# Masked state-space convolution, residual, dense layer and per-batch low-rank adapters

A Trainium2 kernel in raw Bass, and a series of changes to it. Each change is traced through the code, then its result is given.

The vector, scalar and pool engines build each head's convolution kernel in five groups, and the tensor engine multiplies the group factors; high and low parts go to `k_pad` in DRAM. For each of 32 heads, SP loads a shifted `strip` into one of four slots, the tensor engine convolves it with the split input in `xp`, and the vector engine masks the result into `z_all`. A second phase runs 32 tiles of four batch rows: `x_t` plus `z_all` is split again, the tensor engine applies the gathered adapter rows `ag`, the base weight with identity added, and the gathered `b_hl` rows, which reuse half 0 of `strip`. All engines run their own programs and are ordered against each other only by counting semaphores such as `conv_done`, `h_done` and `y_done`, with slots taken modulo `XS`, `TS`, `BS` and `OS`.

## The inputs

The reference program's inputs, by name, type and shape:

~~~text
x: float32 [128, 32, 512]
itok_B_78_3631: int32 [128]
itok_B_6_15: int32 [128]
L0_cond_log_dt: float32 [32]
L0_cond_C: float32 [32, 64, 2]
L0_cond_log_A_real: float32 [32, 64]
L0_cond_A_imag: float32 [32, 64]
L0_cond_D: float32 [32]
L1_cond_base_weight: float32 [512, 512]
L1_cond_base_bias: float32 [512]
L1_cond_lora_A_w: float32 [32, 16, 512]
L1_cond_lora_B_w: float32 [32, 512, 16]
~~~

## The kernel

This version passes the check below.

~~~python
import math
from contextlib import ExitStack
import concourse.bass as bass
from concourse import mybir
F32 = mybir.dt.float32
F32R = mybir.dt.float32r
I32 = mybir.dt.int32
ALU = mybir.AluOpType
ACT = mybir.ActivationFunctionType
P = 128
NB, NH, L = 128, 32, 512
NS = 64
LC = L // P
AD, R = 32, 16
NA, NC = 16, 32
NL = NA + NC
BT = P // NH
NT = NB // BT
BR = BT * R
PAD = P + L
assert NA * NC == L and 2 * NS == P and 2 * BR == P
INV_2PI = 1 / (2 * math.pi)
TWO_PI_HI = 6.28125
TWO_PI_LO = 2 * math.pi - TWO_PI_HI
TURN = 6.283185
SMALL_TURN = 6.283184
ROUND = 1.5 * 2.0 ** 23
LOG2_E = 1 / math.log(2)
LN2_HI = 0.693359375
LN2_LO = math.log(2) - LN2_HI
GROUPS = ((0, 4), (4, 8), (8, 16), (16, 24), (24, 32))
G = 8
NG = len(GROUPS)
XS = 4
ZS = 4
KS = 2
XP = 2
XT = 4
TS = 2
BS = XS
OS = XS
AHEAD = 6
EARLY = NH - 2
NW = 4
PRE = 10
X_AT = {4: 10, 6: 11, 8: 12, 10: 13, 12: 14, 14: 15}
B_AT, A_AT, W_AT = 4, 8, 12
SPLIT_B, SPLIT_A, SPLIT_W = 7, 11, 18
K_AFTER = {2: 0, 3: 7, 4: 14}
STEPS_AT = {3: (4, 5, 6, 7, 8, 9), 4: (11, 12, 13, 14, 15, 16)}
QA = 2
BC = AD * R // NW
assert BC == P and NW == LC == XT and EARLY % XS == TS
def build(nc, x_conv, x_tile, params, table, d_row, length, ids_all, w_t, bias, a_t, b_rows, row_of, out):
    ctx = ExitStack()
    with ctx:
        def sb(name, shape, dt=F32):
            return ctx.enter_context(nc.sbuf_tensor(name, shape, dt))
        def pb(name, shape):
            return ctx.enter_context(nc.psum_tensor(name, shape, F32))
        def sem(name):
            return ctx.enter_context(nc.semaphore(name))
        k_pad = nc.dram_tensor("k_pad", (NH, 2, PAD), F32, kind="Internal").ap()
        b_tab = nc.dram_tensor("b_tab", (2 * AD * R, L), F32, kind="Internal").ap()
        par = sb("par", [P, 7, NH])
        tab = sb("tab", [P, NL + 2])
        dt = sb("dt", [P, NH])
        ea = sb("ea", [P, NH])
        zr = sb("zr", [P, NH])
        zi = sb("zi", [P, NH])
        th = sb("th", [P, NH])
        ez = sb("ez", [P, 3, NH])
        ex = sb("ex", [P, 4, NH])
        ex_i = sb("ex_i", [P, NH], I32)
        an = sb("an", [P, 2, NH])
        cs_x = sb("cs_x", [P, 2, NH])
        cs = sb("cs", [P, 2, NH])
        cs_m = sb("cs_m", [P, 4, NH])
        ct = sb("ct", [P, 2, NH])
        sm = sb("sm", [P, 8, NH])
        mag = sb("mag", [P, NH, NL])
        uu = sb("uu", [P, G, NA + NL])
        vv = sb("vv", [P, G, NA + NL])
        xx = sb("xx", [P, G, NA + NL])
        sines = sb("sines", [P, G, NA + NL])
        gg = sb("gg", [P, KS, G, NA])
        g2 = sb("g2", [P, G, NA])
        ee = sb("ee", [P, KS, G, NC])
        k_sb = sb("k_sb", [NA, KS, G, 2, NC], F32R)
        d_sb = sb("d_sb", [1, NH])
        row0 = sb("row0", [1, NA])
        zero = sb("zero", [2 * NH, P])
        len_sb = sb("len_sb", [P, NB], I32)
        mask = sb("mask", [P, LC, NB])
        pos = mask[:, :, :].bitcast(I32)
        strip = sb("strip", [P, XS, 2, L], F32R)
        xp = sb("xp", [P, XS, LC, 2, P], F32R)
        z_all = sb("z_all", [P, NH, LC, NB])
        w_sb = sb("w_sb", [P, LC, L])
        w_hi = sb("w_hi", [P, LC, L], F32R)
        w_lo = sb("w_lo", [P, LC, L], F32R)
        eye = sb("eye", [P, P])
        a_raw = sb("a_raw", [P, AD, LC * R])
        a_hl = sb("a_hl", [P, AD, 2, LC * R], F32R)
        ids = sb("ids", [P, NB + NT], I32)
        id_f = sb("id_f", [P, 2, NB + NT])
        row_c = sb("row_c", [P, 1])
        b_now = sb("b_now", [P, BS], I32)
        b_idx = sb("b_idx", [P, NT], I32)
        ag = sb("ag", [P, TS, LC, 2, BT, R], F32R)
        own = sb("own", [BR, NH, BT])
        bias_sb = sb("bias_sb", [P, L])
        x_t = sb("x_t", [P, XT, L])
        h_b = sb("h_b", [BR, TS, 2 * P])
        h_s = sb("h_s", [BR, TS, 2 * P])
        h_m = sb("h_m", [BR, TS, P])
        h_hi = sb("h_hi", [P, TS, P], F32R)
        h_lo = sb("h_lo", [P, TS, P], F32R)
        b_hl = strip[:, :, 0, :]
        o_sb = a_raw[:, :, :].rearrange("p a k -> p (a k)").rearrange("p (s l) -> p s l", s=OS)
        k_ps = pb("k_ps", [P, KS, L])
        z_ps = pb("z_ps", [P, ZS, L])
        y_ps = pb("y_ps", [P, TS, L])
        h_ps = z_ps
        par_in, table_in, d_in, len_in, ids_in = (sem(n) for n in ("par_in", "table_in", "d_in", "len_in", "ids_in"))
        w_in, a_in, b_in, bias_in, row_in = (sem(n) for n in ("w_in", "a_in", "b_in", "bias_in", "row_in"))
        x_landed = [sem(f"x_landed{n}") for n in range(NH // XP)]
        strip_landed = [sem(f"strip_landed{s}") for s in range(XS)]
        xt_landed = [sem(f"xt_landed{s}") for s in range(XT)]
        b_landed = [sem(f"b_landed{s}") for s in range(BS)]
        stored = [sem(f"stored{s}") for s in range(OS)]
        tab_hi_stored, tab_lo_stored = sem("tab_hi_stored"), sem("tab_lo_stored")
        k_stored, pad_stored = sem("k_stored"), sem("pad_stored")
        pool_step, dve_step = sem("pool_step"), sem("dve_step")
        pos_ready, zeroed, eye_ready, own_ready = (sem(n) for n in ("pos_ready", "zeroed", "eye_ready", "own_ready"))
        ea_ready, zr_ready, th_ready, den_ready, m_ready, rec_ready = (
            sem(n) for n in ("ea_ready", "zr_ready", "th_ready", "den_ready", "m_ready", "rec_ready"))
        scaled, exponents, mags, angle_ready, cs_ready, phased = (
            sem(n) for n in ("scaled", "exponents", "mags", "angle_ready", "cs_ready", "phased"))
        reduced, sines_ready, factors, k_done, k_hi_done, k_lo_done = (
            sem(n) for n in ("reduced", "sines_ready", "factors", "k_done", "k_hi_done", "k_lo_done"))
        conv_done, z_masked = sem("conv_done"), sem("z_masked")
        x1_done, x1_early, xhi_early, xlo_early = (sem(n) for n in ("x1_done", "x1_early", "xhi_early", "xlo_early"))
        xc_hi_done, xc_lo_done = sem("xc_hi_done"), sem("xc_lo_done")
        w_eye, w_hi_done, w_split = sem("w_eye"), sem("w_hi_done"), sem("w_split")
        a_hi_done, a_split, ids_ready = sem("a_hi_done"), sem("a_split"), sem("ids_ready")
        gathered, act_gathered, idx_ready, idx_copied = (
            sem(n) for n in ("gathered", "act_gathered", "idx_ready", "idx_copied"))
        xhi_done, xlo_done, tab_hi, tab_lo = sem("xhi_done"), sem("xlo_done"), sem("tab_hi"), sem("tab_lo")
        h_done, hb_done, hs_done, h2_done, hm_done, hhi_done, hlo_done = (
            sem(n) for n in ("h_done", "hb_done", "hs_done", "h2_done", "hm_done", "hhi_done", "hlo_done"))
        base_done, y_done, o_done = sem("base_done"), sem("y_done"), sem("o_done")
        def in_chunks(a):
            return a.rearrange("p (c n) -> p c n", c=LC)
        def z_rows(t, h0=0, h1=NH):
            return z_all[:, h0:h1, :, bass.ds(t * BT, BT)].rearrange("p h c b -> p c h b")
        def by_head(a, h0=0, h1=NH):
            return a.rearrange("p c (h b) -> p c h b", b=BT)[:, :, h0:h1, :]
        block = ctx.enter_context(nc.Block())
        @block.sync
        def _(sp):
            def load_x(n):
                sp.dma_start(z_all[:, n * XP:(n + 1) * XP, :, :].rearrange("p h c b -> p h (c b)"),
                             x_conv[:, n * XP:(n + 1) * XP, :]).then_inc(x_landed[n], 16)
            sp.dma_start(par[:, :, :], params).then_inc(par_in, 16)
            sp.dma_start(tab[:, :], table).then_inc(table_in, 16)
            load_x(0)
            load_x(1)
            sp.dma_start(d_sb[:, :], d_row).then_inc(d_in, 16)
            sp.wait_ge(zeroed, 1)
            sp.dma_start(k_pad[:, :, 0:P].rearrange("h e p -> (h e) p"), zero[:, :]).then_inc(pad_stored, 16)
            sp.dma_start(len_sb[:, :], length.to_broadcast((P, NB))).then_inc(len_in, 16)
            for n in range(2, PRE):
                sp.wait_ge(x_landed[n - 2], 16)
                load_x(n)
            def load_strip(h, s):
                src = bass.AP(tensor=k_pad.tensor, offset=k_pad.offset + 2 * h * PAD + 1,
                              ap=[[1, P], [PAD, 2], [1, L]])
                sp.dma_start(strip[:, s, :, :].bitcast(F32), src).then_inc(strip_landed[s], 16)
            sp.wait_ge(pad_stored, 16)
            for h in range(NH):
                for k, (h0, h1) in enumerate(GROUPS):
                    if h == h0:
                        sp.wait_ge(k_stored, 16 * (k + 1))
                if h >= XS:
                    sp.wait_ge(conv_done, h + 1 - XS)
                load_strip(h, h % XS)
                if h in X_AT:
                    load_x(X_AT[h])
                if h == 3:
                    sp.dma_start(ids[:, :], ids_all).then_inc(ids_in, 16)
                    sp.dma_start(row_c[:, :], row_of).then_inc(row_in, 16)
                if h == B_AT:
                    sp.dma_start(x_t[:, :, :], b_rows).then_inc(b_in, 16)
                if h == A_AT:
                    sp.dma_start(a_raw[:, :, :], a_t).then_inc(a_in, 16)
                if h == W_AT:
                    sp.dma_start(w_sb[:, :, :], w_t).then_inc(w_in, 16)
                    sp.dma_start(bias_sb[:, :], bias.to_broadcast((P, L))).then_inc(bias_in, 16)
                if h == 14:
                    sp.wait_ge(tab_hi, NW)
                    sp.dma_start(b_tab[0:AD * R, :].rearrange("(n p) l -> p n l", p=P),
                                 w_hi[:, :, :].bitcast(F32)).then_inc(tab_hi_stored, 16)
                if h == 16:
                    sp.wait_ge(tab_lo, NW)
                    sp.dma_start(b_tab[AD * R:2 * AD * R, :].rearrange("(n p) l -> p n l", p=P),
                                 w_lo[:, :, :].bitcast(F32)).then_inc(tab_lo_stored, 16)
            def load_x_tile(t, s):
                sp.dma_start(x_t[:, s, :], x_tile[t]).then_inc(xt_landed[s], 16)
            def store(t, s):
                sp.wait_ge(o_done, t + 1)
                rows_of = out.rearrange("(t b h) l -> t h b l", b=BT, h=NH)[bass.ds(t, 1), :, :, :]
                sp.dma_start(rows_of.rearrange("o h b l -> (o h) b l"), o_sb[:, s, :]).then_inc(stored[s], 16)
            def pass_tile(t, s):
                sp.wait_ge(xlo_done, t + (1 - XT))
                load_x_tile(t, s % XT)
                if not isinstance(t, int) or t >= AHEAD:
                    store(t - AHEAD, (s - AHEAD) % OS)
            for t in range(XT):
                load_x_tile(t, t)
            for t in range(XT, 2 * OS):
                pass_tile(t, t)
            with sp.Fori(2, NT // OS) as lap:
                for s in range(OS):
                    pass_tile(lap * OS + s, s)
            for t in range(NT - AHEAD, NT):
                store(t, t % OS)
            for s in range(OS):
                sp.wait_ge(stored[s], 16 * (NT // OS))
        @block.gpsimd
        def _(pool):
            steps = [0]
            def link(ins):
                steps[0] += 1
                ins.then_inc(pool_step, 1)
                pool.wait_ge(pool_step, steps[0])
            g = nc.gpsimd
            g.memset(zero[:, :], 0.0).then_inc(zeroed, 1)
            link(g.memset(row0[:, :], 0.0))
            g.memset(row0[:, 0:1], 1.0).then_inc(zeroed, 1)
            link(g.memset(eye[:, :], 0.0))
            g.affine_select(out=eye[:, :], in_=eye[:, :], compare_op=ALU.not_equal, fill=1.0,
                            base=0, pattern=[[-1, P]], channel_multiplier=1).then_inc(eye_ready, 1)
            pool.wait_ge(eye_ready, 1)
            ai = par[:, 1, :]
            def twice(a):
                return a.unsqueeze(1).to_broadcast((P, 2, NH))
            pool.wait_ge(par_in, 16)
            pool.wait_ge(table_in, 16)
            link(g.tensor_scalar(par[:, 3:5, :], par[:, 3:5, :], tab[:, NL:NL + 1], None, ALU.mult))
            link(g.tensor_tensor(sm[:, 1, :], ai, ai, ALU.mult))
            link(g.tensor_tensor(sm[:, 6:8, :], par[:, 4:6, :], twice(ai), ALU.mult))
            pool.wait_ge(ea_ready, 1)
            link(g.tensor_tensor(sm[:, 0, :], ea[:, :], ea[:, :], ALU.mult))
            link(g.tensor_tensor(sm[:, 2, :], sm[:, 0, :], sm[:, 1, :], ALU.add))
            g.tensor_scalar(sm[:, 2, :], sm[:, 2, :], 0.5, None, ALU.mult).then_inc(den_ready, 1)
            pool.wait_ge(den_ready, 1)
            link(g.tensor_tensor(sm[:, 4:6, :], par[:, 2:4, :], twice(ea[:, :]), ALU.mult))
            link(g.tensor_tensor(sm[:, 4, :], sm[:, 4, :], sm[:, 6, :], ALU.subtract))
            g.tensor_tensor(sm[:, 5, :], sm[:, 5, :], sm[:, 7, :], ALU.add).then_inc(m_ready, 1)
            pool.wait_ge(m_ready, 1)
            pool.wait_ge(rec_ready, 1)
            g.tensor_tensor(sm[:, 4:6, :], sm[:, 4:6, :], twice(sm[:, 3, :]), ALU.mult).then_inc(scaled, 1)
            pool.wait_ge(scaled, 1)
            g.iota(pos, pattern=[[P, LC], [0, NB]], base=0, channel_multiplier=1).then_inc(pos_ready, 1)
            link(g.memset(own[:, :, :], 1.0))
            link(g.affine_select(out=own[:, :, :], in_=own[:, :, :], compare_op=ALU.is_ge, fill=0.0, base=0,
                                 pattern=[[0, NH], [-R, BT]], channel_multiplier=1))
            g.affine_select(out=own[:, :, :], in_=own[:, :, :], compare_op=ALU.is_ge, fill=0.0, base=R - 1,
                            pattern=[[0, NH], [R, BT]], channel_multiplier=-1).then_inc(own_ready, 1)
            pool.wait_ge(own_ready, 1)
            link(g.memset(h_lo[BR:P, :, :].bitcast(F32), 0.0))
            for n in range(NW):
                pool.wait_ge(tab_hi, n + 1)
                g.tensor_tensor(w_lo[:, n, :], x_t[:, n, :], w_hi[:, n, :].bitcast(F32),
                                ALU.subtract).then_inc(tab_lo, 1)
            for n in range(NW):
                part = slice(n * AD // NW, (n + 1) * AD // NW)
                pool.wait_ge(a_hi_done, n + 1)
                g.tensor_tensor(a_hl[:, part, 1, :], a_raw[:, part, :], a_hl[:, part, 0, :].bitcast(F32),
                                ALU.subtract).then_inc(a_split, 1)
            pool.wait_ge(w_in, 16)
            for c in range(LC):
                d = w_sb[:, c, c * P:(c + 1) * P]
                g.tensor_tensor(d, d, eye[:, :], ALU.add).then_inc(w_eye, 1)
            pool.wait_ge(w_eye, LC)
            pool.wait_ge(tab_lo_stored, 16)
            for n in range(LC):
                pool.wait_ge(w_hi_done, n + 1)
                g.tensor_tensor(w_lo[:, n, :], w_sb[:, n, :], w_hi[:, n, :].bitcast(F32),
                                ALU.subtract).then_inc(w_split, 1)
            def gather(t, s):
                for q in range(QA, BT):
                    i = pool.value_load(ids[0:1, bass.ds(t * BT + q, 1)], min_val=0, max_val=AD - 1)
                    src = a_hl[:, bass.ds(i, 1), :, :].bitcast(F32).rearrange("p o e (c r) -> p (o e) c r", c=LC)
                    last = g.tensor_copy(ag[:, s, :, :, q, :].rearrange("p c e r -> p e c r"), src)
                last.then_inc(gathered, 1)
            def index_b(t, s):
                g.tensor_copy(b_now[:, s:s + 1], b_idx[:, bass.ds(t, 1)]).then_inc(idx_copied, 1)
                pool.wait_ge(idx_copied, t + 1)
            def gather_b(s):
                g.indirect_dma_start(out=b_hl[:, s, :].bitcast(F32), out_offset=None, in_=b_tab,
                                     in_offset=bass.IndirectOffsetOnAxis(ap=b_now[:, s:s + 1], axis=0)
                                     ).then_inc(b_landed[s], 16)
            pool.wait_ge(tab_hi_stored, 16)
            pool.wait_ge(idx_ready, 1)
            pool.wait_ge(ids_ready, 1)
            pool.wait_ge(a_split, NW)
            pool.wait_ge(w_split, NW)
            for t in range(BS):
                if t >= TS:
                    pool.wait_ge(h_done, t + (1 - TS))
                gather(t, t % TS)
                pool.wait_ge(conv_done, NH - BS + t + 1)
                index_b(t, t)
                gather_b(t)
            with pool.Fori(1, NT // BS) as lap:
                for s in range(BS):
                    t = lap * BS + s
                    pool.wait_ge(y_done, t + (1 - BS))
                    index_b(t, s)
                    pool.wait_ge(h_done, t + (1 - TS))
                    gather(t, s % TS)
                    gather_b(s)
        @block.scalar
        def _(act):
            def split_x(h):
                act.wait_ge(x_landed[h // XP], 16)
                if h >= XS:
                    act.wait_ge(conv_done, h + 1 - XS)
                act.activation(xp[:, h % XS, :, 0, :], z_all[:, h, :, :], ACT.Copy).then_inc(xc_hi_done, 1)
            def magnitudes(n, h0, h1):
                act.wait_ge(exponents, n)
                act.activation(mag[:, h0:h1, :], mag[:, h0:h1, :], ACT.Exp).then_inc(mags, 1)
            def group_sines(k):
                n = GROUPS[k][1] - GROUPS[k][0]
                act.wait_ge(reduced, k + 1)
                act.activation(sines[:, 0:n, :], xx[:, 0:n, :], ACT.Sin, scale=TURN).then_inc(sines_ready, 1)
            def group_store(k):
                (h0, h1), s = GROUPS[k], k % KS
                n = h1 - h0
                act.wait_ge(k_done, k + 1)
                if k >= KS:
                    act.wait_ge(k_stored, 16 * (k + 1 - KS))
                act.activation(k_sb[:, s, 0:n, 0, :], k_ps[0:NA, s, 0:n * NC].rearrange("a (h c) -> a h c", c=NC),
                               ACT.Copy).then_inc(k_hi_done, 1)
                act.wait_ge(k_hi_done, k + 1)
                act.wait_ge(k_lo_done, k + 1)
                if k >= 1:
                    act.wait_ge(k_stored, 16 * k)
                act.dma_start(k_pad[h0:h1, :, P:PAD].rearrange("h e (a c) -> a (h e) c", a=NA),
                              k_sb[:, s, 0:n, :, :].bitcast(F32).rearrange("a h e c -> a (h e) c")
                              ).then_inc(k_stored, 16)
            act.wait_ge(par_in, 16)
            act.activation(ea[:, :], par[:, 0, :], ACT.Exp).then_inc(ea_ready, 1)
            split_x(0)
            split_x(1)
            act.wait_ge(zr_ready, 1)
            act.activation(th[:, :], zr[:, :], ACT.Tanh, scale=0.5).then_inc(th_ready, 1)
            magnitudes(1, 0, GROUPS[1][1])
            act.wait_ge(angle_ready, 1)
            act.activation(cs[:, :, :], cs_x[:, :, :], ACT.Sin, scale=SMALL_TURN).then_inc(cs_ready, 1)
            group_sines(0)
            split_x(2)
            split_x(3)
            group_store(0)
            group_sines(1)
            magnitudes(2, GROUPS[1][1], NH)
            group_store(1)
            group_sines(2)
            for h in range(XS, NH):
                for k, last in K_AFTER.items():
                    if h == last + XS:
                        group_store(k)
                split_x(h)
                for k, at in STEPS_AT.items():
                    if h == at[3]:
                        group_sines(k)
                if SPLIT_B <= h < SPLIT_B + NW:
                    n = h - SPLIT_B
                    act.wait_ge(b_in, 16)
                    act.activation(w_hi[:, n, :], x_t[:, n, :], ACT.Copy).then_inc(tab_hi, 1)
                if SPLIT_A <= h < SPLIT_A + NW:
                    n = h - SPLIT_A
                    part = slice(n * AD // NW, (n + 1) * AD // NW)
                    act.wait_ge(a_in, 16)
                    act.activation(a_hl[:, part, 0, :], a_raw[:, part, :], ACT.Copy).then_inc(a_hi_done, 1)
                if SPLIT_W <= h < SPLIT_W + LC:
                    n = h - SPLIT_W
                    act.wait_ge(w_eye, LC)
                    act.wait_ge(tab_hi_stored, 16)
                    act.activation(w_hi[:, n, :], w_sb[:, n, :], ACT.Copy).then_inc(w_hi_done, 1)
            def gather(t, s):
                for q in range(QA):
                    i = act.value_load(ids[0:1, bass.ds(t * BT + q, 1)], min_val=0, max_val=AD - 1)
                    src = a_hl[:, bass.ds(i, 1), :, :].bitcast(F32).rearrange("p o e (c r) -> p (o e) c r", c=LC)
                    for e in range(2):
                        last = act.activation(ag[:, s, :, e, q, :], src[:, e, :, :], ACT.Copy)
                last.then_inc(act_gathered, 1)
            def x1_hi(t, s, first):
                act.wait_ge(x1_done, t + 1)
                if not first:
                    act.wait_ge(base_done, t + (1 - XS))
                act.activation(xp[:, s % XS, :, 0, :], in_chunks(x_t[:, s % XT, :]), ACT.Copy).then_inc(xhi_done, 1)
            def h_down(t, b):
                act.wait_ge(h_done, t + 1)
                act.activation(h_b[:, b, :], h_ps[BR:P, b, 0:2 * P], ACT.Copy).then_inc(hb_done, 1)
            def h_rounded(t, b, first):
                act.wait_ge(hm_done, t + 1)
                if not first:
                    act.wait_ge(y_done, t + (1 - TS))
                for o in (0, BR):
                    act.activation(h_hi[o:o + BR, b, :], h_m[:, b, :], ACT.Copy).then_inc(hhi_done, 1)
            def step(i, s):
                known, b = isinstance(i, int), (s + 1) % TS
                if not known or i + 3 < NT:
                    x1_hi(i + 3, s + 3, known and i + 3 < XS)
                h_down(i + 1, b)
                if not known or i + 3 < NT:
                    gather(i + 3, b)
                h_rounded(i + 1, b, known and i + 1 < TS)
            act.wait_ge(ids_ready, 1)
            act.wait_ge(a_split, NW)
            act.wait_ge(x1_early, 1)
            act.activation(by_head(xp[:, 0, :, 0, :], 0, EARLY), by_head(in_chunks(x_t[:, 0, :]), 0, EARLY),
                           ACT.Copy).then_inc(xhi_early, 1)
            gather(0, 0)
            act.wait_ge(x1_done, 1)
            act.activation(by_head(xp[:, 0, :, 0, :], EARLY, NH), by_head(in_chunks(x_t[:, 0, :]), EARLY, NH),
                           ACT.Copy).then_inc(xhi_done, 1)
            gather(1, 1)
            h_down(0, 0)
            x1_hi(1, 1, True)
            h_rounded(0, 0, True)
            x1_hi(2, 2, True)
            gather(2, 0)
            for i in range(0, 2):
                step(i, i)
            with act.Fori(0, NT // OS - 2) as lap:
                for s in range(2, OS + 2):
                    step(lap * OS + s, s)
            for i in range(NT - OS - 2, NT - 1):
                step(i, i % OS)
        @block.vector
        def _(dve):
            steps = [0]
            def link(ins):
                steps[0] += 1
                ins.then_inc(dve_step, 1)
                dve.wait_ge(dve_step, steps[0])
            V = nc.vector
            def exp(dst, x):
                c, k, r, q = (ex[:, n, :] for n in range(4))
                link(V.tensor_scalar(c, x, -87.3, 88.0, ALU.max, ALU.min))
                link(V.tensor_scalar(k, c, LOG2_E, ROUND, ALU.mult, ALU.add))
                link(V.tensor_scalar(k, k, -ROUND, None, ALU.add))
                link(V.scalar_tensor_tensor(r, k, -LN2_HI, c, ALU.mult, ALU.add))
                link(V.scalar_tensor_tensor(r, k, -LN2_LO, r, ALU.mult, ALU.add))
                link(V.tensor_scalar(ex_i[:, :], k, 127.0, 2.0 ** 23, ALU.add, ALU.mult))
                link(V.tensor_scalar(q, r, 1 / 5040, None, ALU.mult))
                for n in range(6, 0, -1):
                    link(V.scalar_tensor_tensor(q, q, 1 / math.factorial(n), r, ALU.add, ALU.mult))
                return V.scalar_tensor_tensor(dst, q, 1.0, ex_i[:, :].bitcast(F32), ALU.add, ALU.mult)
            def exponents_of(h0, h1):
                V.tensor_tensor(mag[:, h0:h1, :], zr[:, h0:h1].unsqueeze(2).to_broadcast((P, h1 - h0, NL)),
                                tab[:, 0:NL].unsqueeze(1).to_broadcast((P, h1 - h0, NL)),
                                ALU.mult).then_inc(exponents, 1)
            dve.wait_ge(par_in, 16)
            link(exp(dt[:, :], par[:, 6, :]))
            dve.wait_ge(ea_ready, 1)
            V.scalar_tensor_tensor(zr[:, :], ea[:, :], -1.0, dt[:, :], ALU.mult, ALU.mult).then_inc(zr_ready, 1)
            link(V.tensor_tensor(zi[:, :], par[:, 1, :], dt[:, :], ALU.mult))
            dve.wait_ge(zr_ready, 1)
            dve.wait_ge(table_in, 16)
            exponents_of(0, GROUPS[1][1])
            def small_angles():
                k, a = an[:, 0, :], an[:, 1, :]
                link(V.tensor_scalar(k, zi[:, :], INV_2PI, ROUND, ALU.mult, ALU.add))
                link(V.tensor_scalar(k, k, -ROUND, None, ALU.add))
                link(V.scalar_tensor_tensor(a, k, -TWO_PI_HI, zi[:, :], ALU.mult, ALU.add))
                link(V.scalar_tensor_tensor(a, k, -TWO_PI_LO, a, ALU.mult, ALU.add))
                link(V.tensor_scalar(cs_x[:, 1, :], a, INV_2PI, None, ALU.mult))
                link(V.tensor_scalar(k, cs_x[:, 1, :], -0.25, None, ALU.is_lt))
                V.scalar_tensor_tensor(cs_x[:, 0, :], k, -0.25, cs_x[:, 1, :], ALU.add, ALU.add).then_inc(angle_ready, 1)
            turn = cs_x[:, 1, :]
            def coefficients():
                dve.wait_ge(th_ready, 1)
                link(V.tensor_scalar(ez[:, 0, :], th[:, :], -1.0, 1.0, ALU.mult, ALU.add))
                link(V.reciprocal(ez[:, 1, :], ez[:, 0, :]))
                link(V.scalar_tensor_tensor(ez[:, 2, :], th[:, :], 1.0, ez[:, 1, :], ALU.add, ALU.mult))
                dve.wait_ge(cs_ready, 1)
                dve.wait_ge(scaled, 1)
                link(V.tensor_tensor(cs[:, :, :], cs[:, :, :], ez[:, 2, :].unsqueeze(1).to_broadcast((P, 2, NH)), ALU.mult))
                link(V.tensor_scalar(cs[:, 0, :], cs[:, 0, :], 1.0, None, ALU.add))
                link(V.tensor_tensor(cs_m[:, 0:2, :], cs[:, :, :], sm[:, 4, :].unsqueeze(1).to_broadcast((P, 2, NH)),
                                     ALU.mult))
                link(V.tensor_tensor(cs_m[:, 2:4, :], cs[:, :, :], sm[:, 5, :].unsqueeze(1).to_broadcast((P, 2, NH)),
                                     ALU.mult))
                link(V.tensor_tensor(ct[:, 0, :], cs_m[:, 0, :], cs_m[:, 3, :], ALU.add))
                link(V.tensor_tensor(ct[:, 1, :], cs_m[:, 2, :], cs_m[:, 1, :], ALU.subtract))
            def k_low(k):
                n, s = GROUPS[k][1] - GROUPS[k][0], k % KS
                dve.wait_ge(k_hi_done, k + 1)
                V.tensor_tensor(k_sb[:, s, 0:n, 1, :], k_ps[0:NA, s, 0:n * NC].rearrange("a (h c) -> a h c", c=NC),
                                k_sb[:, s, 0:n, 0, :].bitcast(F32), ALU.subtract).then_inc(k_lo_done, 1)
            def group(k):
                (h0, h1), s = GROUPS[k], k % KS
                n = h1 - h0
                u, v, x = uu[:, 0:n, :], vv[:, 0:n, :], xx[:, 0:n, :]
                lag = tab[:, 0:NL].unsqueeze(1).to_broadcast((P, n, NL))
                def wide(a, m):
                    return a[:, h0:h1].unsqueeze(2).to_broadcast((P, n, m))
                def turns():
                    link(V.tensor_tensor(u[:, :, NA:NA + NL], wide(turn, NL), lag, ALU.mult))
                def phases():
                    c = u[:, :, 2 * NA:NA + NL]
                    V.tensor_scalar(u[:, :, 0:NA], u[:, :, NA:2 * NA], -0.25, None, ALU.add).then_inc(phased, 1)
                    V.tensor_scalar(c, c, tab[:, NL + 1:NL + 2], None, ALU.add).then_inc(phased, 1)
                    dve.wait_ge(phased, 2 * (k + 1))
                def whole():
                    link(V.tensor_scalar(v, u, ROUND, -ROUND, ALU.add, ALU.add))
                def fraction():
                    if k:
                        dve.wait_ge(sines_ready, k)
                    V.tensor_tensor(x, u, v, ALU.subtract).then_inc(reduced, 1)
                def multiply():
                    dve.wait_ge(sines_ready, k + 1)
                    if k >= KS:
                        dve.wait_ge(k_done, k + 1 - KS)
                    link(V.tensor_tensor(gg[:, s, 0:n, :], sines[:, 0:n, 0:NA], wide(ct[:, 0, :], NA), ALU.mult))
                    link(V.tensor_tensor(g2[:, 0:n, :], sines[:, 0:n, NA:2 * NA], wide(ct[:, 1, :], NA), ALU.mult))
                    link(V.tensor_tensor(gg[:, s, 0:n, :], gg[:, s, 0:n, :], g2[:, 0:n, :], ALU.add))
                def scale():
                    dve.wait_ge(mags, 1 if k < 2 else 2)
                    V.tensor_tensor(gg[:, s, 0:n, :], gg[:, s, 0:n, :], mag[:, h0:h1, 0:NA], ALU.mult).then_inc(factors, 1)
                    V.tensor_tensor(ee[:, s, 0:n, :], sines[:, 0:n, 2 * NA:NA + NL], mag[:, h0:h1, NA:NL],
                                    ALU.mult).then_inc(factors, 1)
                return [turns, phases, whole, fraction, multiply, scale]
            def adapter_ids():
                dve.wait_ge(ids_in, 16)
                dve.wait_ge(row_in, 16)
                link(V.tensor_copy(id_f[:, 1, :], ids[:, :]))
                link(V.tensor_scalar(id_f[:, 0, :], id_f[:, 1, :], 0.0, float(AD), ALU.is_lt, ALU.mult))
                link(V.tensor_tensor(id_f[:, 1, :], id_f[:, 1, :], id_f[:, 0, :], ALU.add))
                link(V.tensor_scalar(id_f[:, 0, :], id_f[:, 1, :], 0.0, float(AD - 1), ALU.max, ALU.min))
                V.tensor_copy(ids[:, :], id_f[:, 0, :]).then_inc(ids_ready, 1)
                dve.wait_ge(ids_ready, 1)
                V.tensor_scalar(b_idx[:, :], ids[:, NB:NB + NT], float(R), row_c[:, :], ALU.mult,
                                ALU.add).then_inc(idx_ready, 1)
            def masks():
                dve.wait_ge(pos_ready, 1)
                dve.wait_ge(len_in, 16)
                link(V.tensor_tensor(mask[:, :, :], pos,
                                     len_sb[:, :].unsqueeze(1).to_broadcast((P, LC, NB)), ALU.is_lt))
            def remainder(h):
                dve.wait_ge(xc_hi_done, h + 1)
                V.tensor_tensor(xp[:, h % XS, :, 1, :], z_all[:, h, :, :], xp[:, h % XS, :, 0, :].bitcast(F32),
                                ALU.subtract).then_inc(xc_lo_done, 1)
            def head(h, b0=0, b1=NB):
                dve.wait_ge(conv_done, h + 1)
                V.tensor_tensor(z_all[:, h, :, b0:b1], in_chunks(z_ps[:, h % ZS, :])[:, :, b0:b1], mask[:, :, b0:b1],
                                ALU.mult).then_inc(z_masked, 1)
            small_angles()
            dve.wait_ge(angle_ready, 1)
            turns, phases, whole, fraction, multiply, scale = group(0)
            turns()
            phases()
            whole()
            fraction()
            dve.wait_ge(den_ready, 1)
            V.reciprocal(sm[:, 3, :], sm[:, 2, :]).then_inc(rec_ready, 1)
            coefficients()
            multiply()
            scale()
            turns, phases, whole, fraction, multiply, scale = group(1)
            turns()
            phases()
            k_low(0)
            whole()
            fraction()
            remainder(0)
            multiply()
            scale()
            exponents_of(GROUPS[1][1], NH)
            remainder(1)
            k_low(1)
            turns, phases, whole, fraction, multiply, scale = group(2)
            turns()
            phases()
            whole()
            fraction()
            masks()
            remainder(2)
            remainder(3)
            multiply()
            scale()
            beside = {h: do for k, at in STEPS_AT.items() for h, do in zip(at, group(k))}
            for h in range(XS, NH):
                head(h - XS)
                for k, last in K_AFTER.items():
                    if h == last + XS:
                        k_low(k)
                remainder(h)
                if h in beside:
                    beside[h]()
                if h == 8:
                    adapter_ids()
            def x1_of(t, s, lap):
                dve.wait_ge(xt_landed[s % XT], 16 * (lap + 1))
                xt = by_head(in_chunks(x_t[:, s % XT, :]))
                V.tensor_tensor(xt, xt, z_rows(t), ALU.add).then_inc(x1_done, 1)
            def x1_remainder(t, s):
                dve.wait_ge(xhi_done, t + 1)
                V.tensor_tensor(xp[:, s % XS, :, 1, :], in_chunks(x_t[:, s % XT, :]),
                                xp[:, s % XS, :, 0, :].bitcast(F32), ALU.subtract).then_inc(xlo_done, 1)
            def h_masked(t, b):
                dve.wait_ge(hb_done, t + 1)
                V.tensor_tensor(h_s[:, b, :], h_ps[0:BR, b, 0:2 * P], h_b[:, b, :], ALU.add).then_inc(hs_done, 1)
                dve.wait_ge(hs_done, t + 1)
                V.tensor_tensor(h_s[:, b, 0:P], h_s[:, b, 0:P], h_s[:, b, P:2 * P], ALU.add).then_inc(h2_done, 1)
                dve.wait_ge(h2_done, t + 1)
                V.tensor_tensor(h_m[:, b, :], h_s[:, b, 0:P], own[:, :, :].rearrange("p h b -> p (h b)"),
                                ALU.mult).then_inc(hm_done, 1)
            def h_remainder(t, b):
                dve.wait_ge(hhi_done, 2 * t + 2)
                V.tensor_tensor(h_lo[0:BR, b, :], h_m[:, b, :], h_hi[0:BR, b, :].bitcast(F32),
                                ALU.subtract).then_inc(hlo_done, 1)
            def step(i, s, lap):
                known = isinstance(i, int)
                def there(t):
                    return not known or 0 <= t < NT
                if there(i - 1):
                    dve.wait_ge(y_done, i)
                    if not known or i - 1 >= OS:
                        dve.wait_ge(stored[(s - 1) % OS], 16 * (lap + (s - 1) // OS))
                    V.tensor_tensor(o_sb[:, (s - 1) % OS, :], y_ps[:, (s - 1) % TS, :], bias_sb[:, :],
                                    ALU.add).then_inc(o_done, 1)
                if there(i + 4):
                    x1_of(i + 4, s + 4, lap + (s + 4) // XT)
                if there(i + 1):
                    h_masked(i + 1, (s + 1) % TS)
                if there(i + 3):
                    x1_remainder(i + 3, s + 3)
                if there(i + 1):
                    h_remainder(i + 1, (s + 1) % TS)
            def part_of_x1(h0, h1, done):
                xt = by_head(in_chunks(x_t[:, 0, :]), h0, h1)
                V.tensor_tensor(xt, xt, z_rows(0, h0, h1), ALU.add).then_inc(done, 1)
            def part_of_remainder(h0, h1, done):
                V.tensor_tensor(by_head(xp[:, 0, :, 1, :], h0, h1), by_head(in_chunks(x_t[:, 0, :]), h0, h1),
                                by_head(xp[:, 0, :, 0, :].bitcast(F32), h0, h1), ALU.subtract).then_inc(done, 1)
            for h in range(NH - XS, EARLY):
                head(h)
            dve.wait_ge(xt_landed[0], 16)
            dve.wait_ge(z_masked, EARLY)
            part_of_x1(0, EARLY, x1_early)
            head(NH - 2)
            dve.wait_ge(xhi_early, 1)
            part_of_remainder(0, EARLY, xlo_early)
            head(NH - 1, 0, BT)
            dve.wait_ge(z_masked, NH)
            part_of_x1(EARLY, NH, x1_done)
            dve.wait_ge(xhi_done, 1)
            part_of_remainder(EARLY, NH, xlo_done)
            head(NH - 1, BT, NB)
            dve.wait_ge(own_ready, 1)
            dve.wait_ge(bias_in, 16)
            dve.wait_ge(z_masked, NH + 1)
            x1_of(1, 1, 0)
            h_masked(0, 0)
            x1_remainder(1, 1)
            x1_of(2, 2, 0)
            h_remainder(0, 0)
            x1_remainder(2, 2)
            x1_of(3, 3, 0)
            for i in range(OS + 1):
                step(i, i % OS, i // OS)
            with dve.Fori(1, NT // OS - 2) as lap:
                for s in range(1, OS + 1):
                    step(lap * OS + s, s, lap)
            for i in range(NT - 2 * OS + 1, NT + 1):
                step(i, i % OS, i // OS)
        @block.tensor
        def _(pe):
            def keep_warm(n):
                for _ in range(n):
                    nc.tensor.matmul(y_ps[:, 0, :], xp[:, 0, 0, 0, :], xp[:, 0, :, 0, :], start=True, stop=True)
            def group(k):
                (h0, h1), s = GROUPS[k], k % KS
                pe.wait_ge(factors, 2 * (k + 1))
                if k >= KS:
                    pe.wait_ge(k_lo_done, k + 1 - KS)
                for i in range(h1 - h0):
                    nc.tensor.matmul(k_ps[0:NA, s, i * NC:(i + 1) * NC], gg[:, s, i, :], ee[:, s, i, :],
                                     start=(i == 0), stop=False)
                nc.tensor.matmul(k_ps[0:NA, s, 0:(h1 - h0) * NC:NC], row0[:, :], d_sb[:, h0:h1],
                                 start=False, stop=True).then_inc(k_done, 1)
            def head(h):
                pe.wait_ge(strip_landed[h % XS], 16 * (h // XS + 1))
                pe.wait_ge(xc_lo_done, h + 1)
                if h >= ZS:
                    pe.wait_ge(z_masked, h + 1 - ZS)
                terms = [(m, t, e) for m in range(LC) for t, e in ((0, 0), (0, 1), (1, 0))]
                for n, (m, t, e) in enumerate(terms):
                    last = nc.tensor.matmul(z_ps[:, h % ZS, m * P:L], strip[:, h % XS, t, m * P:(m + 1) * P],
                                            xp[:, h % XS, 0:LC - m, e, :], start=(n == 0), stop=(n == len(terms) - 1))
                last.then_inc(conv_done, 1)
            pe.wait_ge(d_in, 16)
            pe.wait_ge(zeroed, 2)
            group(0)
            pe.wait_ge(xc_hi_done, 1)
            keep_warm(6)
            group(1)
            keep_warm(6)
            for h in range(NH):
                head(h)
                for k, last in K_AFTER.items():
                    if h == last:
                        group(k)
            def tile_h(t, s, first):
                pe.wait_ge(gathered, t + 1)
                pe.wait_ge(act_gathered, t + 1)
                pe.wait_ge(xlo_done, t + 1)
                if not first:
                    pe.wait_ge(hs_done, t + (1 - TS))
                for c in range(LC):
                    last = nc.tensor.matmul(h_ps[:, s % TS, 0:2 * P],
                                            ag[:, s % TS, c, :, :, :].rearrange("p e b r -> p (e b r)"),
                                            xp[:, s % XS, c, :, :].rearrange("p e n -> p (e n)"),
                                            start=(c == 0), stop=(c == LC - 1))
                last.then_inc(h_done, 1)
            def tile_base(t, s, first):
                if not first:
                    pe.wait_ge(o_done, t + (1 - TS))
                terms = [(c, e, w) for c in range(LC) for e, w in ((0, w_hi), (0, w_lo), (1, w_hi))]
                for n, (c, e, w) in enumerate(terms):
                    last = nc.tensor.matmul(y_ps[:, s % TS, :], xp[:, s % XS, c, e, :], w[:, c, :],
                                            start=(n == 0), stop=False)
                last.then_inc(base_done, 1)
            def tile_b(t, s, lap):
                b = s % TS
                pe.wait_ge(b_landed[s % BS], 16 * (lap + 1))
                pe.wait_ge(hlo_done, t + 1)
                nc.tensor.matmul(y_ps[:, b, :], h_hi[:, b, :], b_hl[:, s % BS, :], start=False, stop=False)
                nc.tensor.matmul(y_ps[:, b, :], h_lo[:, b, :], b_hl[:, s % BS, :],
                                 start=False, stop=True).then_inc(y_done, 1)
            pe.wait_ge(z_masked, EARLY)
            pe.wait_ge(w_split, NW)
            pe.wait_ge(xlo_early, 1)
            tile_h(0, 0, True)
            for t in range(TS):
                tile_base(t, t, True)
                tile_h(t + 1, t + 1, t + 1 < TS)
                tile_b(t, t, 0)
            for t in range(TS, OS):
                tile_h(t + 1, t + 1, False)
                tile_base(t, t, False)
                tile_b(t, t, 0)
            with pe.Fori(1, NT // OS - 1) as lap:
                for s in range(OS):
                    t = lap * OS + s
                    tile_h(t + 1, s + 1, False)
                    tile_base(t, s, False)
                    tile_b(t, s, lap)
            for t in range(NT - OS, NT):
                if t + 1 < NT:
                    tile_h(t + 1, t + 1, False)
                tile_base(t, t, False)
                tile_b(t, t, NT // OS - 1)
def kernel(**inputs):
    import numpy as np
    import concourse.bacc as bacc
    from concourse.bass_utils import run_bass_kernel_spmd
    g = {k: np.asarray(v) for k, v in inputs.items()}
    def both(a):
        return np.concatenate([a.T, a.T], axis=0)
    c = g["L0_cond_C"]
    c_0 = np.concatenate([c[..., 0].T, c[..., 1].T], axis=0)
    c_1 = np.concatenate([c[..., 1].T, c[..., 0].T], axis=0)
    params = np.stack([both(g["L0_cond_log_A_real"]), both(g["L0_cond_A_imag"]), c_0, c_1, c_1, c_0,
                       np.broadcast_to(g["L0_cond_log_dt"][None, :], (P, NH))], axis=1)
    table = np.zeros((P, NL + 2), np.float32)
    table[:, 0:NL] = np.concatenate([NC * np.arange(NA), np.arange(NC)])
    table[:, NL] = np.repeat((1.0, -1.0), NS)
    table[:, NL + 1] = np.repeat((-0.25, 0.0), NS)
    ids = g["itok_B_6_15"]
    arrays = {
        "x_conv": g["x"].reshape(NB, NH, LC, P)[..., ::-1].transpose(3, 1, 2, 0).reshape(P, NH, L),
        "x_tile": g["x"].reshape(NT, BT, NH, LC, P).transpose(0, 4, 3, 2, 1).reshape(NT, P, L),
        "params": params,
        "table": table,
        "d_row": g["L0_cond_D"].reshape(1, NH),
        "length": g["itok_B_78_3631"].reshape(1, NB),
        "ids_all": np.concatenate([np.broadcast_to(ids, (P, NB)), np.broadcast_to(
            ids.reshape(1, NT, BT, 1), (2, NT, BT, R)).transpose(0, 2, 3, 1).reshape(P, NT)], axis=1),
        "w_t": g["L1_cond_base_weight"].T.reshape(LC, P, L).transpose(1, 0, 2),
        "bias": g["L1_cond_base_bias"].reshape(1, L),
        "a_t": g["L1_cond_lora_A_w"].reshape(AD, R, LC, P).transpose(3, 0, 2, 1).reshape(P, AD, LC * R),
        "b_rows": g["L1_cond_lora_B_w"].transpose(0, 2, 1).reshape(NW, P, L).transpose(1, 0, 2),
        "row_of": (AD * R * (np.arange(P) // BR) + np.arange(P) % R).astype(np.float32).reshape(P, 1),
    }
    arrays = {k: np.ascontiguousarray(v) for k, v in arrays.items()}
    nc = bacc.Bacc("TRN2", target_bir_lowering=False, num_devices=1)
    args = [nc.dram_tensor(k, a.shape, mybir.dt.from_np(a.dtype), kind="ExternalInput").ap()
            for k, a in arrays.items()]
    args.append(nc.dram_tensor("out", (NB * NH, L), F32, kind="ExternalOutput").ap())
    build(nc, *args)
    r = run_bass_kernel_spmd(nc, [arrays], core_ids=[0])
    return r.results[0]["out"].reshape(NB, NH, L)
~~~

## The check

Each version is built for the chip and then run in the instruction-level simulator with its race detector on. The run must end, and the outputs must be finite and agree with the reference within bounds. A version can fail by a data race (a PSUM bank conflict among them), a semaphore race, a deadlock, NaN or inf, wrong values, a read of memory that it has not written, or a refusal by the build. The simulator fills memory that was never written with NaN and refuses most reads of bytes that still belong to an earlier tile.

## Change 1, to the kernel above

~~~diff
--- before.py
+++ after.py
@@ -164,14 +164,14 @@
                              x_conv[:, n * XP:(n + 1) * XP, :]).then_inc(x_landed[n], 16)
             sp.dma_start(par[:, :, :], params).then_inc(par_in, 16)
             sp.dma_start(tab[:, :], table).then_inc(table_in, 16)
+            sp.dma_start(d_sb[:, :], d_row).then_inc(d_in, 16)
             load_x(0)
             load_x(1)
-            sp.dma_start(d_sb[:, :], d_row).then_inc(d_in, 16)
             sp.wait_ge(zeroed, 1)
             sp.dma_start(k_pad[:, :, 0:P].rearrange("h e p -> (h e) p"), zero[:, :]).then_inc(pad_stored, 16)
+            sp.dma_start(x_t[:, :, :], b_rows).then_inc(b_in, 16)
             sp.dma_start(len_sb[:, :], length.to_broadcast((P, NB))).then_inc(len_in, 16)
             for n in range(2, PRE):
-                sp.wait_ge(x_landed[n - 2], 16)
                 load_x(n)
             def load_strip(h, s):
                 src = bass.AP(tensor=k_pad.tensor, offset=k_pad.offset + 2 * h * PAD + 1,
~~~

The change issues the `d_row` load earlier, adds a load of `b_rows` into `x_t` before the `len_sb` load, and drops the `x_landed` waits between early `load_x` calls. Two things are to be checked: whether `b_in` at 16 means that no load of `b_rows` can still write `x_t`, and whether each `split_x` reads `z_all` only after its `load_x` has landed.

`B_AT` is still 4 and its load is untouched, so SP issues `sp.dma_start(x_t[:, :, :], b_rows).then_inc(b_in, 16)` twice: before the `len_sb` load and after the strip load of head 4. `b_in` ends at 32. The one line that waits on it is `act.wait_ge(b_in, 16)`, in front of the scalar copies `x_t` to `w_hi` at `h` = 7 to 10. A count of 16 can be the first load alone, so the second may be writing `x_t` under the copy.

Equal source bytes do not save the read: it races.

`split_x(h)` begins with `act.wait_ge(x_landed[h // XP], 16)`. Each of the 16 semaphores counts one `load_x`, so that place holds; the dropped waits only paced SP.

Verdict: it fails with a data race.

Result: the version failed with a data race.

~~~text
RaceCondition: Single-core race (core 0)
READ(x_t) without proper synchronization with prior op WRITE(x_t) that updates b_in to 32, but this READ only waited on b_in >= 16. The prior op is SDMA packets on HWDGE queue of SP (qSPDynamicHW) engines 0,1,2,3,4,5,6,7,8,9,10,11,12,13,14,15 (#24 on engine 0).
Prior Instruction I-81 :  SP DMACopy out=[dt.float32@x_t_set:[[2048, 128], [1, 2048]]] in=[dt.float32@b_rows_set:[[2048, 128], [1, 2048]]] queue=qSPDynamicHW mode=Copy oob_is_err=True cce_op=AluOpType.bypass single_packet=False ant_dge_precooked=True  update:S[b_in]+=16
Current Instruction I-795 : ACT Activation wait:S[b_in]>=16 out=[dt.float32r@w_hi_set:[[2048, 128], [1, 512]]] in=[dt.float32@x_t_set:[[2048, 128], [1, 512]], 0, 1, 0] func=ActivationFunctionType.Copy  update:S[tab_hi]++1
~~~

## Change 2, to the kernel above

~~~diff
--- before.py
+++ after.py
@@ -374,7 +374,7 @@
                         group_store(k)
                 split_x(h)
                 for k, at in STEPS_AT.items():
-                    if h == at[3]:
+                    if h == at[4] + 1:
                         group_sines(k)
                 if SPLIT_B <= h < SPLIT_B + NW:
                     n = h - SPLIT_B
@@ -594,7 +594,7 @@
             remainder(3)
             multiply()
             scale()
-            beside = {h: do for k, at in STEPS_AT.items() for h, do in zip(at, group(k))}
+            beside = {h: do for k, at in STEPS_AT.items() for h, do in zip(at, group(k) + [lambda: None])}
             for h in range(XS, NH):
                 head(h - XS)
                 for k, last in K_AFTER.items():
~~~

The change moves the scalar engine's `group_sines` for the groups in `STEPS_AT` to one head after `at[4]`, and appends an empty step to the list zipped into `beside`. Two things are to be checked: whether `split_x(at[4] + 1)` can finish while the vector engine waits for `sines_ready` in `multiply`, and whether `beside` still holds all six steps of each group at their heads.

`at[4] + 1` is 9 for group 3 and 16 for group 4. The vector engine waits in `multiply` at `h` = 8 for `sines_ready` 4, after `head(4)` and `remainder(8)`, so `z_masked` is 5 and `xc_lo_done` 9. `split_x(9)` needs `x_landed[4]`, loaded before the head loop, and `conv_done` 6. Tensor `head(5)` needs `xc_lo_done` 6, `z_masked` 2 and a strip that SP loads at `conv_done` 2. The tensor `group(3)`, which needs the later `scale`, stands after `head(7)`. So `split_x(9)` finishes; `reduced` is already 4 from head 7, and `group_sines(3)` runs.

At `h` = 15 the counts are 12 and 16. `split_x(16)` needs `x_landed[8]`, also loaded early, and `conv_done` 13; `head(12)` needs `xc_lo_done` 13, `z_masked` 9 and a strip issued at `conv_done` 9. `group(4)` stands after `head(14)`. The scalar's `group_store(2)` at 4 and `group_store(3)` at 11 need no vector step later than those heads, and its waits on `b_in` and `a_in` are met by loads that SP issues at heads 4 and 8.

Each tuple in `STEPS_AT` has six heads and `group(k)` returns six functions. `zip` stops after six pairs, leaving the empty step unpaired, and heads 4–9 and 11–16 share no key.

Verdict: it passes the check.

Result: the version passed the check.

## Change 3, to the kernel above

~~~diff
--- before.py
+++ after.py
@@ -42,9 +42,9 @@
 AHEAD = 6
 EARLY = NH - 2
 NW = 4
-PRE = 10
-X_AT = {4: 10, 6: 11, 8: 12, 10: 13, 12: 14, 14: 15}
-B_AT, A_AT, W_AT = 4, 8, 12
+PRE = 8
+X_AT = {3: 8, 5: 9, 7: 10, 9: 11, 11: 12, 13: 13, 15: 14, 17: 15}
+A_AT, W_AT = 5, 12
 SPLIT_B, SPLIT_A, SPLIT_W = 7, 11, 18
 K_AFTER = {2: 0, 3: 7, 4: 14}
 STEPS_AT = {3: (4, 5, 6, 7, 8, 9), 4: (11, 12, 13, 14, 15, 16)}
@@ -105,7 +105,6 @@
         ids = sb("ids", [P, NB + NT], I32)
         id_f = sb("id_f", [P, 2, NB + NT])
         row_c = sb("row_c", [P, 1])
-        b_now = sb("b_now", [P, BS], I32)
         b_idx = sb("b_idx", [P, NT], I32)
         ag = sb("ag", [P, TS, LC, 2, BT, R], F32R)
         own = sb("own", [BR, NH, BT])
@@ -164,14 +163,14 @@
                              x_conv[:, n * XP:(n + 1) * XP, :]).then_inc(x_landed[n], 16)
             sp.dma_start(par[:, :, :], params).then_inc(par_in, 16)
             sp.dma_start(tab[:, :], table).then_inc(table_in, 16)
+            sp.dma_start(d_sb[:, :], d_row).then_inc(d_in, 16)
             load_x(0)
             load_x(1)
-            sp.dma_start(d_sb[:, :], d_row).then_inc(d_in, 16)
             sp.wait_ge(zeroed, 1)
             sp.dma_start(k_pad[:, :, 0:P].rearrange("h e p -> (h e) p"), zero[:, :]).then_inc(pad_stored, 16)
+            sp.dma_start(x_t[:, :, :], b_rows).then_inc(b_in, 16)
             sp.dma_start(len_sb[:, :], length.to_broadcast((P, NB))).then_inc(len_in, 16)
             for n in range(2, PRE):
-                sp.wait_ge(x_landed[n - 2], 16)
                 load_x(n)
             def load_strip(h, s):
                 src = bass.AP(tensor=k_pad.tensor, offset=k_pad.offset + 2 * h * PAD + 1,
@@ -190,8 +189,6 @@
                 if h == 3:
                     sp.dma_start(ids[:, :], ids_all).then_inc(ids_in, 16)
                     sp.dma_start(row_c[:, :], row_of).then_inc(row_in, 16)
-                if h == B_AT:
-                    sp.dma_start(x_t[:, :, :], b_rows).then_inc(b_in, 16)
                 if h == A_AT:
                     sp.dma_start(a_raw[:, :, :], a_t).then_inc(a_in, 16)
                 if h == W_AT:
@@ -291,37 +288,28 @@
                                 ALU.subtract).then_inc(w_split, 1)
             def gather(t, s):
                 for q in range(QA, BT):
-                    i = pool.value_load(ids[0:1, bass.ds(t * BT + q, 1)], min_val=0, max_val=AD - 1)
+                    i = pool.value_load(ids[0:1, t * BT + q:t * BT + q + 1], min_val=0, max_val=AD - 1)
                     src = a_hl[:, bass.ds(i, 1), :, :].bitcast(F32).rearrange("p o e (c r) -> p (o e) c r", c=LC)
                     last = g.tensor_copy(ag[:, s, :, :, q, :].rearrange("p c e r -> p e c r"), src)
                 last.then_inc(gathered, 1)
-            def index_b(t, s):
-                g.tensor_copy(b_now[:, s:s + 1], b_idx[:, bass.ds(t, 1)]).then_inc(idx_copied, 1)
-                pool.wait_ge(idx_copied, t + 1)
-            def gather_b(s):
-                g.indirect_dma_start(out=b_hl[:, s, :].bitcast(F32), out_offset=None, in_=b_tab,
-                                     in_offset=bass.IndirectOffsetOnAxis(ap=b_now[:, s:s + 1], axis=0)
-                                     ).then_inc(b_landed[s], 16)
+            def gather_b(t):
+                g.indirect_dma_start(out=b_hl[:, t % BS, :].bitcast(F32), out_offset=None, in_=b_tab,
+                                     in_offset=bass.IndirectOffsetOnAxis(ap=b_idx[:, t:t + 1], axis=0)
+                                     ).then_inc(b_landed[t % BS], 16)
             pool.wait_ge(tab_hi_stored, 16)
             pool.wait_ge(idx_ready, 1)
             pool.wait_ge(ids_ready, 1)
             pool.wait_ge(a_split, NW)
             pool.wait_ge(w_split, NW)
-            for t in range(BS):
+            for t in range(NT):
                 if t >= TS:
                     pool.wait_ge(h_done, t + (1 - TS))
                 gather(t, t % TS)
-                pool.wait_ge(conv_done, NH - BS + t + 1)
-                index_b(t, t)
+                if t < BS:
+                    pool.wait_ge(conv_done, NH - BS + t + 1)
+                else:
+                    pool.wait_ge(y_done, t + (1 - BS))
                 gather_b(t)
-            with pool.Fori(1, NT // BS) as lap:
-                for s in range(BS):
-                    t = lap * BS + s
-                    pool.wait_ge(y_done, t + (1 - BS))
-                    index_b(t, s)
-                    pool.wait_ge(h_done, t + (1 - TS))
-                    gather(t, s % TS)
-                    gather_b(s)
         @block.scalar
         def _(act):
             def split_x(h):
~~~

The change reschedules the `x_conv`, `b_rows` and `a_t` loads, drops SP's `x_landed` waits, removes `b_now`, and unrolls the pool tile loop with `b_idx` as the direct index. Two things are to be checked: whether `h_done` and `y_done` free `ag` and `b_hl` before each refill without a cycle of waits, and whether `b_in` orders the reads of `x_t` after its load of `b_rows`.

`tile_h(t - 2)` is the previous reader of `ag` slot t % 2, and its last matmul raises `h_done` to t - 1, the count waited on before `gather(t, t % TS)`. `tile_b(t - 4)` is the previous reader of `b_hl` slot t % 4 and raises `y_done` to t - 3, the count before `gather_b(t)`; the first four wait for `conv_done` 29 + t.

For a cycle, take the tensor order: `tile_h(t)` stands before `tile_b(t - 1)`. It needs `gather(t)`, which follows `gather_b(t - 1)` and so needs `tile_b(t - 5)`, already past. `tile_b(t)` needs `gather_b(t)`, hence `tile_b(t - 4)`. Each of these waits points backwards. `b_idx` is written once, before `idx_ready`, so its columns need no copy.

The `B_AT` load is gone, so one DMA brings `b_in` to 16, and the scalar copies wait for that. The pool's reads of `x_t` follow `tab_hi`, raised by those copies. SP waits for `tab_hi` and `tab_lo` at 4 before `load_x_tile` rewrites `x_t`. Load n of `x_conv` keeps its own `x_landed[n]`; for n from 8 it is issued at head 2n - 13, ahead of `split_x(2n)`.

Verdict: it passes the check.

Result: the version passed the check.
